# A change to a kernel

A Trainium2 kernel in Tile for eight cores. Each change is traced through the code before it is run; then its result is given, and at the end why.

## The inputs

From the reference program:

~~~python
kernel_name = 'mk_conv_preact_d1_conv_nhwc256_90a124'
_drawn_inputs = setup_float32
def setup_float32(seed: int = 0):
    np.random.seed(seed)
    _w = jnp.asarray
    def _rec_inputs():
        import jax
        import jax.numpy as jnp
        _gk = jax.random.key(0)
        x = -0.0003929 + 0.9999 * jax.random.normal(jax.random.fold_in(_gk, 1), (16, 64, 64, 256), jnp.float32)
        return x
    x = _rec_inputs()
    def _L0_conv_setup():
        import jax, jax.numpy as jnp
        import numpy as np
        B, H, W, C = (16, 64, 64, 256)
        key = jax.random.key(0)
        k1, k2, k3 = jax.random.split(key, 3)
        x = jax.random.normal(k1, (B, H, W, C), dtype=jnp.float32)
        W_qkv = jax.random.normal(k2, (C, 3 * C), dtype=jnp.float32) / np.sqrt(C)
        W_out = jax.random.normal(k3, (C, C), dtype=jnp.float32) / np.sqrt(C)
        b_out = jnp.zeros((C,), dtype=jnp.float32)
        return {'x': x, 'W_qkv': W_qkv, 'W_out': W_out, 'b_out': b_out}
    _L0_conv_all = _L0_conv_setup()
    _L0_conv_in = {k: v for k, v in _L0_conv_all.items() if k in ('W_qkv', 'W_out', 'b_out', )}
    del _L0_conv_all
    return {
        "x": x,
        "L0_conv_W_qkv": _L0_conv_in["W_qkv"],
        "L0_conv_W_out": _L0_conv_in["W_out"],
        "L0_conv_b_out": _L0_conv_in["b_out"],
    }
def setup_float32(seed=0):
    import zlib
    import numpy as np
    out = dict(_drawn_inputs(seed))
    spreads = {'L0_conv_b_out': (0.0, 0.1)}
    factors = {}
    for name, (base, spread) in spreads.items():
        noise = np.random.default_rng([zlib.crc32(name.encode()), seed]).standard_normal(out[name].shape)
        drawn = base * np.exp(spread * noise) if base else spread * noise
        out[name] = jnp.asarray(drawn.astype(out[name].dtype))
    for name, factor in factors.items():
        out[name] = (out[name] * factor).astype(out[name].dtype)
    return out
def setup_inputs():
    return {k: jnp.asarray(v).astype(jnp.bfloat16) for k, v in setup_float32(0).items()}
~~~

## The kernel

This version passes the check below.

~~~python
import ml_dtypes
import numpy as np
from concourse import bass, mybir
from concourse.libnrt import PhysicalAddress, logical_to_physical_core_id
from concourse.replica_groups import get_dma_mask_from_physical
GROUPS = [list(range(8))]
WAVES = [4, 4, 2, 2, 2]
LAND = 6
BF = mybir.dt.bfloat16
F32 = mybir.dt.float32
ALU = mybir.AluOpType
ACTF = mybir.ActivationFunctionType
WARM = 10
def _order():
    o = []
    for s in """tr00 tr01 stat0 weights tr10 tr11 bprep0 k00 k01 bpreq0 stat1 t00 t01 send0
        bprep1 k10 k11 bpreq1 t10 t11 send1
        c10 tr20 c20 tr21 c30 tr22 c40 f00 f01 c11 tr23 c21 stat2 c31 tr30 c41 f10 f11
        bprep2 k20 k21 t20 k22 t21 k23 t22 bpreq2 t23 send2 tr31 tr32 tr33 stat3 c12 tr40 c22 tr41 c32 tr42 c42 f20 f21 f22 f23
        bprep3 k30 k31 t30 k32 t31 k33 t32 bpreq3 t33 send3 tr43 stat4 c13 bprep4 c23 k40 c33 k41 c43 f30 t40 k42 f31 t41 k43 f32 t42 f33 t43
        bpreq4 send4 c14 c24 c34 c44 f40 f41 f42 f43""".split():
        if s == "weights":
            o.append((s,))
            continue
        s = s.replace("bpreq", "bprep2_").replace("bprep2_", "B")
        if s[0] == "B":
            o.append(("bprep2", int(s[1:])))
        elif s[:2] in ("c1", "c2", "c3", "c4"):
            o.append((s[:2], int(s[2])))
        elif s[:2] == "tr":
            o.append(("tr", int(s[2]), int(s[3])))
        elif s[:4] == "stat" or s[:4] == "send":
            o.append((s[:4], int(s[4])))
        elif s[:5] == "bprep":
            o.append(("bprep", int(s[5])))
        else:
            o.append((s[0], int(s[1]), int(s[2])))
    return o
ORDER = _order()
def input_shard_spec():
    return {}
def _phys(arm, rank):
    chip0 = arm.logical - arm.logical % 8
    return logical_to_physical_core_id(chip0 + rank, arm.node_id_4, trn_type="TRN2")
def kernel(tc, ins, outs):
    nc = tc.nc
    x = ins["x"]
    out = outs[0]
    xrows = x.rearrange("b h w c -> (b h w) c")
    orows = out.rearrange("b h w c -> (b h w) c")
    pid = nc.sync.partition_id()
    gs = sorted({g for g in WAVES})
    ident_np = np.eye(128, dtype=np.float32).astype(ml_dtypes.bfloat16)
    g_np = np.kron(np.eye(16), np.ones((8, 8)) / 8.0).astype(np.float32)
    sel_np = np.zeros((8, 32, 4 * len(gs)), np.float32)
    for gi, g in enumerate(gs):
        for p in range(8):
            for r in range(8):
                if r // g == p // g:
                    for s in range(4):
                        sel_np[p, r * 4 + s, gi * 4 + s] = 1.0 / g
    ident_d = nc.inline_tensor(ident_np, name="ident_c")
    g_d = nc.inline_tensor(g_np, name="gmat_c")
    sel_d = nc.inline_tensor(sel_np.reshape(8 * 32, 4 * len(gs)), name="sel_c")
    waves = []
    b0 = 0
    for g in WAVES:
        waves.append((g, b0, 4096 // g, 8 // g))
        b0 += 8 // g
    assert b0 == 16
    wave_first = []
    n = 0
    for g, b, n_w, nch in waves:
        wave_first.append(n)
        n += nch
    nw = len(waves)
    E = mybir.EngineType
    with (
        tc.sbuf_pool(name="const", bufs=1) as cp,
        tc.sbuf_pool(name="xp", bufs=16) as xp,
        tc.sbuf_pool(name="wp", bufs=2) as wp,
        tc.sbuf_pool(name="ep", bufs=2) as ep,
        tc.sbuf_pool(name="op", bufs=3) as op,
        tc.psum_pool(name="pt", bufs=2) as pt,
        tc.psum_pool(name="pm", bufs=2) as pm,
        tc.psum_pool(name="pT", bufs=1) as pT,
    ):
        stl = [cp.tile([32, 128], F32, name=f"stl{w}") for w in range(nw)]
        tls = [
            cp.tile([128, g - 1, 2, 257], BF, name=f"tl{w}") if g > 1 else None
            for w, (g, b, n_w, nch) in enumerate(waves)
        ]
        lands = [cp.tile([128, 7, 1024], BF, name=f"land{i}") for i in range(LAND)]
        shared = [t[:] for t in (*stl, *(t for t in tls if t is not None), *lands)]
        xn, xT = [], []
        ident = cp.tile([128, 128], BF, name="ident")
        gmat = cp.tile([128, 128], F32, name="gmat")
        wqkv = cp.tile([128, 2, 768], BF, name="wqkv")
        wout = cp.tile([128, 2, 256], BF, name="wout")
        sel = cp.tile([32, 4 * len(gs)], F32, name="sel")
        bout = cp.tile([1, 256], BF, name="bout")
        ones = cp.tile([128, 512], BF, name="ones")
        ident2 = cp.tile([128, 2, 256], BF, name="ident2")
        wqT = cp.tile([128, 2, 256], BF, name="wqT")
        wvT = cp.tile([128, 2, 256], BF, name="wvT")
        wvo = cp.tile([128, 2, 256], BF, name="wvo")
        wqs = cp.tile([128, 256], F32, name="wqs")
        def load_chunk(w, k):
            g, b, n_w, nch = waves[w]
            t = xp.tile([128, 4, 258], BF, name="xn")
            src = xrows[bass.ds(pid * n_w + (b * 4096 + k * 512), 512), :]
            nc.sync.dma_start(out=t[:, :, 0:256], in_=src.rearrange("(p t) c -> p t c", t=4))
            nc.gpsimd.memset(t[:, :, 256:257], 1.0)
            xn.append(t)
        def loads():
            nc.scalar.dma_start(out=ident[:], in_=ident_d[:, :])
            for k in range(waves[0][3]):
                load_chunk(0, k)
            nc.scalar.dma_start(out=gmat[:], in_=g_d[:, :])
            nc.scalar.dma_start(out=wqkv[:], in_=ins["L0_conv_W_qkv"].rearrange("(c p) d -> p c d", p=128))
            nc.sync.dma_start(out=sel[:], in_=sel_d[bass.ds(pid * 32, 32), :])
            nc.scalar.dma_start(out=wout[:], in_=ins["L0_conv_W_out"].rearrange("(c p) d -> p c d", p=128))
            nc.scalar.dma_start(out=bout[:], in_=ins["L0_conv_b_out"].rearrange("(o c) -> o c", o=1))
            for w in range(1, nw):
                for k in range(waves[w][3]):
                    load_chunk(w, k)
            nc.gpsimd.memset(ident2[:], 0.0)
            for c in range(2):
                nc.gpsimd.tensor_copy(ident2[:, c, c * 128 : (c + 1) * 128], ident[:])
        def warm():
            nc.vector.memset(ones[:], 1.0)
            ps = pt.tile([128, 512], F32, name="ptx")
            for i in range(WARM):
                nc.tensor.matmul(ps[:], lhsT=ones[:, 0:128], rhs=ones[:], start=True, stop=True)
        def weights():
            for off, dst in ((0, wqT), (512, wvT)):
                ps = pt.tile([128, 2, 256], BF, name="ptx")
                for dc in range(2):
                    for cc in range(2):
                        nc.tensor.transpose(
                            ps[:, dc, cc * 128 : (cc + 1) * 128],
                            wqkv[:, cc, off + dc * 128 : off + (dc + 1) * 128],
                            ident[:],
                        )
                nc.scalar.copy(dst[:], ps[:])
            ps = pt.tile([128, 2, 256], F32, name="ptx")
            for cc in range(2):
                for ec in range(2):
                    nc.tensor.matmul(
                        ps[:, cc, :], lhsT=wvT[:, ec, cc * 128 : (cc + 1) * 128], rhs=wout[:, ec, :],
                        start=ec == 0, stop=ec == 1,
                    )
            nc.scalar.copy(wvo[:], ps[:])
            ps = pt.tile([128, 2, 256], F32, name="ptx")
            for dc in range(2):
                nc.tensor.matmul(ps[:, 0, :], lhsT=ones[:, 0:128], rhs=wqT[:, dc, :], start=dc == 0, stop=dc == 1)
            nc.scalar.copy(wqs[:], ps[:, 0, :])
        bss = {}
        st_w = {}
        def tr(w, k):
            g, b, n_w, nch = waves[w]
            if k == 0:
                bss[w] = wp.tile([128, 2, nch, 6], F32, name="bs")
            t = xn[wave_first[w] + k]
            ps = pt.tile([128, 2, 512], BF, name="ptx")
            for j in range(4):
                for cc in range(2):
                    nc.tensor.transpose(
                        ps[:, cc, j * 128 : (j + 1) * 128], t[:, j, cc * 128 : (cc + 1) * 128], ident[:]
                    )
            tt = xp.tile([128, 2, 512], BF, name="xT")
            nc.scalar.copy(tt[:], ps[:])
            xT.append(tt)
            for cc in range(2):
                nc.vector.bn_stats(bss[w][:, cc, k, :], tt[:, cc, :])
        def stat(w):
            st = wp.tile([128, 2, 2], F32, name="st")
            sq = wp.tile([128, 2], F32, name="sq")
            for cc in range(2):
                nc.vector.bn_aggr(st[:, cc, :], bss[w][:, cc, :, :].rearrange("p k s -> p (k s)"))
            nc.vector.tensor_tensor(sq[:], st[:, :, 0], st[:, :, 0], ALU.mult)
            nc.vector.tensor_tensor(st[:, :, 1], st[:, :, 1], sq[:], ALU.add)
            ps = pt.tile([4, 128], F32, name="ptx")
            nc.tensor.matmul(ps[:], lhsT=st[:].rearrange("p c s -> p (c s)"), rhs=gmat[:], start=True, stop=True)
            stx = wp.tile([4, 128], F32, name="stx")
            nc.vector.tensor_copy(stx[:], ps[:])
            inc = cc_.remote_dma_broadcast_einops(
                stl[w][:], stx[:], remote_sem=sem_st[w], repeat="R p f -> S (R p) f"
            )
            cc_.wait_inc(sem_st[w], inc, acquire=[stl[w][:]])
        def bprep(w):
            gi = gs.index(waves[w][0])
            ps = pt.tile([128, 2, 2], F32, name="ptx")
            nc.tensor.matmul(
                ps[:].rearrange("p c s -> p (c s)"), lhsT=stl[w][:], rhs=sel[:, gi * 4 : gi * 4 + 4],
                start=True, stop=True,
            )
            gst = wp.tile([128, 2, 2], F32, name="gst")
            nc.vector.tensor_copy(gst[:], ps[:])
            nm = wp.tile([128, 2], F32, name="nm")
            a = wp.tile([128, 2], F32, name="a")
            nc.vector.tensor_tensor(a[:], gst[:, :, 0], gst[:, :, 0], ALU.mult)
            nc.vector.tensor_tensor(a[:], gst[:, :, 1], a[:], ALU.subtract)
            nc.vector.tensor_scalar(a[:], a[:], 0.0, 1e-5, ALU.max, ALU.add)
            nc.scalar.activation(a[:], a[:], ACTF.Ln)
            nc.scalar.activation(a[:], a[:], ACTF.Exp, scale=-0.5)
            wk = wp.tile([128, 2, 256], BF, name="wk")
            for cc in range(2):
                nc.vector.tensor_scalar(wk[:, cc, :], wqkv[:, cc, 256:512], a[:, cc : cc + 1], None, ALU.mult)
            nc.vector.tensor_scalar(nm[:], gst[:, :, 0], -1.0, None, ALU.mult)
            st_w[w] = dict(gst=gst, nm=nm, a=a, wk=wk)
        def bprep2(w):
            d = st_w[w]
            nm, a, gst = d["nm"], d["a"], d["gst"]
            bw = wp.tile([128, 2, 256], F32, name="bw")
            mbc = wp.tile([128, 2, 2, 128], BF, name="mbc")
            for cc in range(2):
                nc.vector.tensor_scalar(
                    bw[:, cc, :], wqs[:], nm[:, cc : cc + 1], a[:, cc : cc + 1], ALU.mult, ALU.mult
                )
                nc.vector.tensor_scalar(mbc[:, 0, cc, :], ones[:, 0:128], nm[:, cc : cc + 1], None, ALU.mult)
                nc.vector.tensor_scalar(mbc[:, 1, cc, :], ones[:, 0:128], gst[:, cc, 0:1], None, ALU.mult)
            d.update(bw=bw, mbc=mbc)
        es = {}
        def kmm(w, k):
            tt, wk = xT[wave_first[w] + k], st_w[w]["wk"]
            kp = pm.tile([128, 4, 256], F32, name="mm")
            for j in range(4):
                for cc in range(2):
                    nc.tensor.matmul(
                        kp[:, j, :], lhsT=tt[:, cc, j * 128 : (j + 1) * 128], rhs=wk[:, cc, :],
                        start=cc == 0, stop=cc == 1,
                    )
            e = ep.tile([128, 4, 256], BF, name="e")
            nc.scalar.activation(e[:], kp[:], ACTF.Exp)
            es[w, k] = e
        def tmm(w, k):
            nch = waves[w][3]
            if k == 0:
                st_w[w]["T"] = pT.tile([128, 2, 512], F32, name="T")
            T, e, t = st_w[w]["T"], es[w, k], xn[wave_first[w] + k]
            for j in range(4):
                for dc in range(2):
                    nc.tensor.matmul(
                        T[:, dc, 0:257], lhsT=e[:, j, dc * 128 : (dc + 1) * 128], rhs=t[:, j, 0:257],
                        start=k == 0 and j == 0, stop=k == nch - 1 and j == 3,
                        skip_group_check=True,
                    )
        def tsend(w):
            g = waves[w][0]
            T, tl = st_w[w]["T"], tls[w]
            if g == 1:
                return
            tx = wp.tile([128, 2, 257], BF, name="tx")
            nc.vector.tensor_copy(tx[:, 0, :], T[:, 0, 0:257])
            nc.scalar.copy(tx[:, 1, :], T[:, 1, 0:257])
            for arm in tc.SwitchCoreId([E.Pool], n=256):
                r = arm.logical % 8
                base = r - r % g
                for d in range(1, g):
                    ph = _phys(arm, base + (r + d) % g)
                    pa = PhysicalAddress.from_phys(ph, node_id=arm.node_id_4)
                    cc_.remote_dma(
                        tl[:, d - 1, :, :], tx[:], remote_sem=sem_t[w], pid=pa.pnc, routing_id=pa.rid,
                        dma_engine_mask=get_dma_mask_from_physical(arm.pa.phys, ph),
                    )
            cc_.wait_inc(sem_t[w], 16 * (g - 1), acquire=[tl[:]])
            st_w[w]["tx"] = tx
        def c1(w):
            g = waves[w][0]
            d = st_w[w]
            tl = tls[w]
            T = pT.tile([128, 2, 512], F32, name="T")
            for i in range(g):
                for dc in range(2):
                    nc.tensor.matmul(
                        T[:, dc, 0:257], lhsT=ident[:], rhs=d["tx"][:, dc, :] if i == 0 else tl[:, i - 1, dc, :],
                        start=i == 0, stop=i == g - 1, skip_group_check=True,
                    )
            rc = wp.tile([128, 2], F32, name="rc")
            nc.vector.reciprocal(rc[:], T[:, :, 256])
            tn = wp.tile([128, 2, 256], BF, name="tn")
            nc.vector.tensor_scalar(tn[:, 0, :], T[:, 0, 0:256], rc[:, 0:1], None, ALU.mult)
            nc.scalar.activation(tn[:, 1, :], T[:, 1, 0:256], ACTF.Copy, scale=rc[:, 1:2])
            d["tn"] = tn
        def c2(w):
            d = st_w[w]
            ps = pt.tile([128, 2, 256], F32, name="ptx")
            for cc in range(2):
                for dc in range(2):
                    nc.tensor.matmul(
                        ps[:, cc, :], lhsT=d["tn"][:, dc, cc * 128 : (cc + 1) * 128], rhs=wqT[:, dc, :],
                        start=dc == 0, stop=dc == 1,
                    )
            rt = wp.tile([128, 2, 256], BF, name="rt")
            for cc in range(2):
                nc.vector.scalar_tensor_tensor(
                    rt[:, cc, :], ps[:, cc, :], d["a"][:, cc : cc + 1], d["bw"][:, cc, :], ALU.mult, ALU.add
                )
            d["rt"] = rt
        def c3(w):
            d = st_w[w]
            ps = pt.tile([128, 2, 256], F32, name="ptx")
            for qc in range(2):
                for cc in range(2):
                    nc.tensor.matmul(
                        ps[:, qc, :], lhsT=d["rt"][:, cc, qc * 128 : (qc + 1) * 128], rhs=wvo[:, cc, :],
                        start=cc == 0, stop=cc == 1,
                    )
            m2 = wp.tile([128, 2, 256], BF, name="m2")
            for qc in range(2):
                nc.vector.scalar_tensor_tensor(
                    m2[:, qc, :], ps[:, qc, :], d["a"][:, qc : qc + 1], ident2[:, qc, :], ALU.mult, ALU.add
                )
            d["m2"] = m2
        def c4(w):
            d = st_w[w]
            mbc, m2 = d["mbc"], d["m2"]
            ps = pt.tile([128, 256], F32, name="ptx")
            nc.tensor.matmul(ps[:], lhsT=ones[0:1, 0:128], rhs=bout[:], start=True, stop=False)
            for qc in range(2):
                nc.tensor.matmul(ps[:], lhsT=mbc[:, 1, qc, :], rhs=ident2[:, qc, :], start=False, stop=False)
            for qc in range(2):
                nc.tensor.matmul(ps[:], lhsT=mbc[:, 0, qc, :], rhs=m2[:, qc, :], start=False, stop=qc == 1)
            bias = wp.tile([128, 1, 256], F32, name="bias")
            nc.scalar.copy(bias[:, 0, :], ps[:])
            d["bias"] = bias
        def fin(w, k):
            g, b, n_w, nch = waves[w]
            d = st_w[w]
            tt = xT[wave_first[w] + k]
            fp = pm.tile([128, 4, 256], F32, name="mm")
            for j in range(4):
                for cc in range(2):
                    nc.tensor.matmul(
                        fp[:, j, :], lhsT=tt[:, cc, j * 128 : (j + 1) * 128], rhs=d["m2"][:, cc, :],
                        start=cc == 0, stop=cc == 1,
                    )
            mine = op.tile([128, 1024], BF, name="mine")
            nc.vector.tensor_tensor(
                mine[:].rearrange("p (t c) -> p t c", t=4), fp[:], d["bias"][:].to_broadcast([128, 4, 256]), ALU.add
            )
            i = wave_first[w] + k
            land = lands[i % LAND]
            s = sem_o[i]
            if i >= LAND:
                up = cc_.remote_sem_update_broadcast(sem_f[i - LAND], release=[land[:]])
                cc_.wait_inc(sem_f[i - LAND], up.ins.remote_sem_inc(), acquire_for_writing=[land[:]], block_collective=True)
            for arm in tc.SwitchCoreId([E.Pool], n=256):
                r = arm.logical % 8
                if r == 0:
                    cc_.wait_entry_barrier(synchronizes=[land[:]])
                    cc_.wait_inc(s, 7 * 8, acquire=[land[:]])
                    continue
                root = _phys(arm, 0)
                mask = get_dma_mask_from_physical(arm.pa.phys, root)
                if mask == 0xFFFF:
                    mask = 0x5555 if r % 2 else 0xAAAA
                pa = PhysicalAddress.from_phys(root, node_id=arm.node_id_4)
                cc_.remote_dma(
                    land[:, r - 1, :], mine[:], remote_sem=s, pid=pa.pnc, routing_id=pa.rid, dma_engine_mask=mask,
                )
            region = orows[b * 4096 : b * 4096 + 8 * n_w, :].rearrange(
                "(r k p t) c -> k p r (t c)", r=8, k=nch, p=128, t=4
            )
            with tc.If(pid == 0):
                nc.sync.dma_start(out=region[k][:, 0:1, :], in_=mine[:].rearrange("p (o f) -> p o f", o=1))
                nc.sync.dma_start(out=region[k][:, 1:8, :], in_=land[:])
        nc.scalar.preload_act_table_set("natural_log_exp_and_others")
        n_f = 16 - LAND
        with (
            tc.collective(replica_groups=GROUPS, shared_outs=shared, sems=2 * nw + 16 + n_f) as cc_,
            tc.manual_schedule(engines={E.PE, E.DVE, E.Activation}),
        ):
            sem_st = cc_.sems[0:nw]
            sem_t = cc_.sems[nw : 2 * nw]
            sem_o = cc_.sems[2 * nw : 2 * nw + 16]
            sem_f = cc_.sems[2 * nw + 16 :]
            loads()
            warm()
            for name, *args in ORDER:
                {"tr": tr, "stat": stat, "weights": weights, "bprep": bprep, "bprep2": bprep2, "k": kmm, "t": tmm,
                 "send": tsend, "c1": c1, "c2": c2, "c3": c3, "c4": c4, "f": fin}[name](*args)
~~~

## The check

Each version is built for the chip and then run in the instruction-level simulator with its race detector on. The run must end, and the outputs must be finite and agree with the reference within bounds. A version can fail by a data race, a semaphore race, a deadlock, NaN or inf, wrong values, a read of memory that it has not written, or a refusal by the build. The simulator fills memory that was never written with NaN and refuses most reads of bytes that still belong to an earlier tile. Tile gives a tile its slot at its first write; tiles of one tag take their slots in the order in which the code first writes them, while other ready work may be reordered; a deadlock over slots is found when the kernel is built. The race detector takes semaphore waits and drains, with what follows from them, as order. Queue order serves between TensorE's matmuls and transposes, except in the row-tile case below; on another engine it does not order a compute instruction's write after an earlier compute instruction's read, whatever the distance. It also counts as data races, when nothing orders them, two engines on one PSUM bank and 32-partition quadrant, reads included; two matmuls from different row tiles of one tiling mode into one bank and quadrant; and two Pool instructions in which different Q7 cores both read or both write the same 16 partitions, the cores being counted from each operand's start partition. A wait on an engine's compute instruction covers its earlier compute instructions. Most reads of SBUF or PSUM bytes last written under another tensor's name are refused, padding included.

## Change 1, to the kernel above

~~~diff
--- before.py
+++ after.py
@@ -1,3 +1,4 @@
+import re
 import ml_dtypes
 import numpy as np
 from concourse import bass, mybir
@@ -5,36 +6,26 @@
 from concourse.replica_groups import get_dma_mask_from_physical
 GROUPS = [list(range(8))]
 WAVES = [4, 4, 2, 2, 2]
-LAND = 6
+LAND = 7
 BF = mybir.dt.bfloat16
 F32 = mybir.dt.float32
 ALU = mybir.AluOpType
 ACTF = mybir.ActivationFunctionType
-WARM = 10
+WARM = 8
 def _order():
     o = []
-    for s in """tr00 tr01 stat0 weights tr10 tr11 bprep0 k00 k01 bpreq0 stat1 t00 t01 send0
-        bprep1 k10 k11 bpreq1 t10 t11 send1
-        c10 tr20 c20 tr21 c30 tr22 c40 f00 f01 c11 tr23 c21 stat2 c31 tr30 c41 f10 f11
-        bprep2 k20 k21 t20 k22 t21 k23 t22 bpreq2 t23 send2 tr31 tr32 tr33 stat3 c12 tr40 c22 tr41 c32 tr42 c42 f20 f21 f22 f23
-        bprep3 k30 k31 t30 k32 t31 k33 t32 bpreq3 t33 send3 tr43 stat4 c13 bprep4 c23 k40 c33 k41 c43 f30 t40 k42 f31 t41 k43 f32 t42 f33 t43
-        bpreq4 send4 c14 c24 c34 c44 f40 f41 f42 f43""".split():
-        if s == "weights":
-            o.append((s,))
-            continue
-        s = s.replace("bpreq", "bprep2_").replace("bprep2_", "B")
-        if s[0] == "B":
-            o.append(("bprep2", int(s[1:])))
-        elif s[:2] in ("c1", "c2", "c3", "c4"):
-            o.append((s[:2], int(s[2])))
-        elif s[:2] == "tr":
-            o.append(("tr", int(s[2]), int(s[3])))
-        elif s[:4] == "stat" or s[:4] == "send":
-            o.append((s[:4], int(s[4])))
-        elif s[:5] == "bprep":
-            o.append(("bprep", int(s[5])))
-        else:
-            o.append((s[0], int(s[1]), int(s[2])))
+    for s in """d0 d1 warm tr00 tr01 stat0 weights d2 tr10 tr11 stat1 d3 d4 d5 bprep0 k00 k01 t00 t01 send0 bpreq0 tr20 bprep1
+        k10 tr21 c10 k11 c20 t10 c30 t11 f00 f01 c40 send1 o00 o01 bpreq1
+        tr22 tr23 stat2 c11 tr30 c21 tr31 c31 bprep2 k20 f10 f11 c41 o10 o11 bpreq2
+        k21 t20 k22 t21 k23 t22 t23 send2 tr32 tr33 stat3 c12 tr40 c22 tr41 c32 tr42 f20 f21 c42 o20 o21
+        bprep3 bpreq3 k30 k31 t30 k32 t31 k33 t32 t33 send3 f22 f23 o22 o23 tr43 stat4 c13 c23 c33 bprep4 bpreq4
+        k40 k41 t40 k42 t41 k43 t42 t43 send4 f30 f31 c43 o30 o31 f32 f33 o32 o33
+        c14 c24 c34 f40 f41 c44 o40 o41 f42 f43 o42 o43""".split():
+        m = re.fullmatch(r"(warm|weights|stat|send|bprep|bpreq|tr|c|[ktfod])(\d*)", s)
+        name, digits = m.groups()
+        if name == "c":
+            name, digits = "c" + digits[0], digits[1:]
+        o.append((name, *(int(d) for d in digits)))
     return o
 ORDER = _order()
 def input_shard_spec():
@@ -77,7 +68,7 @@
     E = mybir.EngineType
     with (
         tc.sbuf_pool(name="const", bufs=1) as cp,
-        tc.sbuf_pool(name="xp", bufs=16) as xp,
+        tc.sbuf_pool(name="xp", bufs=12) as xp,
         tc.sbuf_pool(name="wp", bufs=2) as wp,
         tc.sbuf_pool(name="ep", bufs=2) as ep,
         tc.sbuf_pool(name="op", bufs=3) as op,
@@ -108,25 +99,29 @@
         def load_chunk(w, k):
             g, b, n_w, nch = waves[w]
             t = xp.tile([128, 4, 258], BF, name="xn")
+            nc.gpsimd.memset(t[:, :, 255:257], 1.0)
             src = xrows[bass.ds(pid * n_w + (b * 4096 + k * 512), 512), :]
             nc.sync.dma_start(out=t[:, :, 0:256], in_=src.rearrange("(p t) c -> p t c", t=4))
-            nc.gpsimd.memset(t[:, :, 256:257], 1.0)
             xn.append(t)
-        def loads():
-            nc.scalar.dma_start(out=ident[:], in_=ident_d[:, :])
-            for k in range(waves[0][3]):
-                load_chunk(0, k)
-            nc.scalar.dma_start(out=gmat[:], in_=g_d[:, :])
-            nc.scalar.dma_start(out=wqkv[:], in_=ins["L0_conv_W_qkv"].rearrange("(c p) d -> p c d", p=128))
-            nc.sync.dma_start(out=sel[:], in_=sel_d[bass.ds(pid * 32, 32), :])
-            nc.scalar.dma_start(out=wout[:], in_=ins["L0_conv_W_out"].rearrange("(c p) d -> p c d", p=128))
-            nc.scalar.dma_start(out=bout[:], in_=ins["L0_conv_b_out"].rearrange("(o c) -> o c", o=1))
-            for w in range(1, nw):
-                for k in range(waves[w][3]):
-                    load_chunk(w, k)
-            nc.gpsimd.memset(ident2[:], 0.0)
-            for c in range(2):
-                nc.gpsimd.tensor_copy(ident2[:, c, c * 128 : (c + 1) * 128], ident[:])
+        def load(i):
+            if i == 0:
+                load_chunk(0, 0)
+                load_chunk(0, 1)
+                nc.scalar.dma_start(out=ident[:], in_=ident_d[:, :])
+                nc.scalar.dma_start(out=gmat[:], in_=g_d[:, :])
+                nc.gpsimd.memset(ident2[:], 0.0)
+                for c in range(2):
+                    nc.gpsimd.tensor_copy(ident2[:, c, c * 128 : (c + 1) * 128], ident[:])
+            elif i == 1:
+                load_chunk(1, 0)
+                load_chunk(1, 1)
+                nc.sync.dma_start(out=sel[:], in_=sel_d[bass.ds(pid * 32, 32), :])
+                nc.scalar.dma_start(out=wqkv[:], in_=ins["L0_conv_W_qkv"].rearrange("(c p) d -> p c d", p=128))
+                nc.scalar.dma_start(out=wout[:], in_=ins["L0_conv_W_out"].rearrange("(c p) d -> p c d", p=128))
+                nc.scalar.dma_start(out=bout[:], in_=ins["L0_conv_b_out"].rearrange("(o c) -> o c", o=1))
+            elif i >= 3:
+                for k in range(waves[i - 1][3]):
+                    load_chunk(i - 1, k)
         def warm():
             nc.vector.memset(ones[:], 1.0)
             ps = pt.tile([128, 512], F32, name="ptx")
@@ -172,7 +167,7 @@
             nc.scalar.copy(tt[:], ps[:])
             xT.append(tt)
             for cc in range(2):
-                nc.vector.bn_stats(bss[w][:, cc, k, :], tt[:, cc, :])
+                nc.vector.bn_stats(bss[w][:, cc, k, :], ps[:, cc, :])
         def stat(w):
             st = wp.tile([128, 2, 2], F32, name="st")
             sq = wp.tile([128, 2], F32, name="sq")
@@ -196,9 +191,9 @@
                 start=True, stop=True,
             )
             gst = wp.tile([128, 2, 2], F32, name="gst")
-            nc.vector.tensor_copy(gst[:], ps[:])
             nm = wp.tile([128, 2], F32, name="nm")
             a = wp.tile([128, 2], F32, name="a")
+            nc.vector.tensor_copy(gst[:], ps[:])
             nc.vector.tensor_tensor(a[:], gst[:, :, 0], gst[:, :, 0], ALU.mult)
             nc.vector.tensor_tensor(a[:], gst[:, :, 1], a[:], ALU.subtract)
             nc.vector.tensor_scalar(a[:], a[:], 0.0, 1e-5, ALU.max, ALU.add)
@@ -325,6 +320,7 @@
             bias = wp.tile([128, 1, 256], F32, name="bias")
             nc.scalar.copy(bias[:, 0, :], ps[:])
             d["bias"] = bias
+        fps = {}
         def fin(w, k):
             g, b, n_w, nch = waves[w]
             d = st_w[w]
@@ -336,6 +332,11 @@
                         fp[:, j, :], lhsT=tt[:, cc, j * 128 : (j + 1) * 128], rhs=d["m2"][:, cc, :],
                         start=cc == 0, stop=cc == 1,
                     )
+            fps[w, k] = fp
+        def out_chunk(w, k):
+            g, b, n_w, nch = waves[w]
+            d = st_w[w]
+            fp = fps[w, k]
             mine = op.tile([128, 1024], BF, name="mine")
             nc.vector.tensor_tensor(
                 mine[:].rearrange("p (t c) -> p t c", t=4), fp[:], d["bias"][:].to_broadcast([128, 4, 256]), ALU.add
@@ -370,14 +371,13 @@
         n_f = 16 - LAND
         with (
             tc.collective(replica_groups=GROUPS, shared_outs=shared, sems=2 * nw + 16 + n_f) as cc_,
-            tc.manual_schedule(engines={E.PE, E.DVE, E.Activation}),
+            tc.manual_schedule(engines={E.PE, E.DVE, E.Activation, E.Pool}),
         ):
             sem_st = cc_.sems[0:nw]
             sem_t = cc_.sems[nw : 2 * nw]
             sem_o = cc_.sems[2 * nw : 2 * nw + 16]
             sem_f = cc_.sems[2 * nw + 16 :]
-            loads()
-            warm()
             for name, *args in ORDER:
-                {"tr": tr, "stat": stat, "weights": weights, "bprep": bprep, "bprep2": bprep2, "k": kmm, "t": tmm,
-                 "send": tsend, "c1": c1, "c2": c2, "c3": c3, "c4": c4, "f": fin}[name](*args)
+                {"d": load, "warm": warm, "tr": tr, "stat": stat, "weights": weights, "bprep": bprep, "bpreq": bprep2,
+                 "k": kmm, "t": tmm, "send": tsend, "c1": c1, "c2": c2, "c3": c3, "c4": c4, "f": fin,
+                 "o": out_chunk}[name](*args)
~~~

### Trace

1. The hunks, in order.
- `import re`; `LAND` 6 to 7, `WARM` 10 to 8. Seven `land` tiles, index `i % LAND`, `n_f = 9`.
- `_order`: a new order string and a regex parser; loads `d0..d5`, `warm` and `o` steps join it.
- `xp` goes from 16 to 12 slots, for tags `xn` and `xT`.
- `load_chunk`: the memset covers 255:257 and precedes the DMA.
- `loads` is split into `load(i)`.
- `bn_stats` reads `ps` (PSUM) instead of `tt`.
- `bprep`: the `tensor_copy` into `gst` moves below two tile() calls.
- `fin` is split into `fin` and `out_chunk`, with `fps` carrying the PSUM tile.
- `manual_schedule` gains `E.Pool`; the dispatch table changes.

2. Parser. `d0` gives ("d", 0), `warm` gives ("warm",), `tr00` gives ("tr", 0, 0). `c10` matches `c` with digits "10" and becomes ("c1", 0). `bpreq0` goes to `bprep2`. `t00` cannot match `tr`, so it falls to the class and gives ("t", 0, 0). Every name is a key of the table. `d2` meets no branch and does nothing.

3. Chunk numbering. `WAVES = [4,4,2,2,2]` gives nch 2, 2, 4, 4, 4, so there are 16 chunks. `d0` makes chunks 0-1, `d1` 2-3, `d3` 4-7 (wave 2), `d4` 8-11 (wave 3), `d5` 12-15 (wave 4). This is also the order of `wave_first`, so `xn` indices are right.

4. Memset overlap. Does column 255 lose data? The memset on Pool writes 255 and 256, then the DMA writes 0:256, a write after a write on a tracked tile, so the DMA waits. Column 255 ends with x and column 256 with 1.0. `rhs=t[:, j, 0:257]` reads written bytes only.

5. Space. Per partition `xn` is 2064 B and `xT` 2048 B. Four fewer slots of each frees over 16 KB; a seventh `land` adds 7*1024*2 = 14336 B. The total falls.

6. `xn` slots, the main question. There are 12 slots. `d0`, `d1`, `d3` and `d4` fill all twelve with chunks 0-11. `d5` stands before `bprep0 k00 k01 t00 t01 send0`. Chunk 12's first write is now `nc.gpsimd.memset(t[:, :, 255:257], 1.0)`, on Pool, and it needs a released `xn`.
- The last reader of chunk 0 is `tmm(0,0)` (`rhs=t[:, j, 0:257]`), of chunk 1 `tmm(0,1)`. Chunks 2 and 3 end at `t10` and `t11`; the rest end at `t20` and later.
- Chunks 12 and 13 can take the slots freed by `t00` and `t01`.
- Chunk 14 needs a third release, at the earliest `t10` (or `t11`).

7. Can `t00` and `t01` run while Pool sits at chunk 12's memset? They need `e`, from `k00`, from `wk`, from `bprep0`, from `stl[0]`. The broadcast for that is issued in `stat(0)`, which is traced before `d3..d5`. `stat1` too is before `d5`. So nothing behind the memset is needed, and chunks 12 and 13 get their slots on every core.

8. Can `t10` run while Pool sits at chunk 14's memset? PE is under `manual_schedule`, and the PE order reads `k10 tr21 c10 k11 c20 t10`. So `c10` precedes `t10` on PE.
- `c1(0)` has matmuls with `rhs=... tl[:, i - 1, dc, :]` for i = 1..3. Those bytes come from the other cores, under `cc_.wait_inc(sem_t[w], 16 * (g - 1), acquire=[tl[:]])`, which is 48 for g = 4.
- The writers are the `cc_.remote_dma` calls in `tsend(0)`, inside `tc.SwitchCoreId([E.Pool], n=256)`. They run on Pool and are traced at `send0`, after `d5`.
- With `E.Pool` now in the manual set, Pool's instructions keep the code's order, so `send0` lies behind the memsets of chunks 12-15.

9. The chain for one core: memset of chunk 14 waits for `t10`; `t10` is behind `c10` on PE; `c10` waits for `tl0`; `tl0` waits for `send0` on Pool; `send0` is behind the memset of chunk 14. All eight cores run the same order, so no peer's send arrives either. Is there another slot? Chunks 4-13 end still later, at `t20` or after, which are also behind `c10` on PE. The cycle is closed even without the peers, since the builder sees `c10` depend on the acquire placed after `send0`.

10. Did the old code escape it? It had 16 `xn` slots, so no load ever waited for a release, and Pool was not in the manual set. Both hunks remove that.

11. A second slot check, `xT`. `tr40` writes the thirteenth; it needs `xT[0]`, whose last reader is `f00`, earlier on PE. `tr43` needs `xT[3]`, read last by `f11`, also earlier. No cycle there.

12. `mm` with the split `fin`. Two slots of two banks each. `f00 f01` hold both until `o00 o01`, and only `c40` and `send1` lie between, neither taking `mm`. In `k20 f10 f11 c41 o10 o11`, `f11` needs `k20`'s tile, released by its Exp. The later pairs `f20 f21`, `f22 f23`, `f30 f31`, `f32 f33`, `f40 f41`, `f42 f43` each reach their `o` before another `mm`.

13. `pT` has one slot: `send0` reads T of wave 0 before `c10` takes it, and `t10` comes after `c10`'s readers. `wp` third uses: `a` in `bprep2` follows `c30`; `mbc` in `bpreq2` follows `c40`; `m2` in `c32` follows `f01` and `c40`. All close.

14. `bn_stats` from `ps`: VectorE may read PSUM at any dtype, as the Trainium skill states on its PSUM page. ScalarE copies the same bank, and two engines there collide, but both accesses are on one tile, whose same-bank pairs Tile orders.

15. Weighing. Steps 8 and 9 show a cycle fixed by the written orders of PE and Pool and the count of twelve slots; it does not depend on timing. It rests on the manual schedule keeping code order on Pool, as its name and the hand-written order imply. The other changes close. The forecast is a slot deadlock, found when the kernel is built, at the first write of chunk 14's `xn`.

Verdict before the run: it deadlocks (chance of passing: 7 in 100).

### Result

The version deadlocked.

~~~text
concourse.bass_interp.DeadlockException: Deadlock detected!
Tile xn_316 (needed by I-317, InstMemset from kernel.py::102) is waiting for a slot of tag 'xn' (without tag= or offset=, a tile's tag is its name) of pool 'xp' (bufs=12); all of that tag's slots are held by xn_166, xn_169, xn_286, xn_289, xn_292, xn_295, xn_298, xn_301, xn_304, xn_307, xn_310, xn_313.
If the tiles on a line above must be live at the same time, raise bufs= for their tag or give some of them another tag.
Core 0, ins I-318, InstDMACopy from kernel.py::104 deadlocked waiting for instruction I-317, InstMemset from kernel.py::102 to complete in instruction I-318
Core 0, ins I-320, InstMemset from kernel.py::102 deadlocked waiting for instruction I-317, InstMemset from kernel.py::102 to start in instruction I-320
Core 0, ins I-321, InstDMACopy from kernel.py::104 deadlocked waiting for instruction I-320, InstMemset from kernel.py::102 to complete in instruction I-321
Core 0, ins I-321, InstDMACopy from kernel.py::104 deadlocked waiting for instruction I-318, InstDMACopy from kernel.py::104 to start in instruction I-321
Core 0, ins I-379, BassTileSwitchBlock from kernel.py::252 deadlocked waiting for instruction I-320, InstMemset from kernel.py::102 to start in instruction I-379
Core 0, ins I-1148, InstRemoteWaitInc from kernel.py::262 deadlocked waiting for instruction I-1048, InstRemoteDMAHostgenTriggerAnt from kernel.py::258 to start in instruction I-1148
Core 0, ins I-1148, InstRemoteWaitInc from kernel.py::262 deadlocked waiting for instruction I-595, InstRemoteDMAHostgenTriggerAnt from kernel.py::258 to start in instruction I-1148
Core 0, ins I-1148, InstRemoteWaitInc from kernel.py::262 deadloc
~~~

## Trying a fix

Steps 8 and 9 found it. xn_316 is chunk 14; xn_310 and xn_313 are chunks 12 and 13, and xn_166 and xn_169, chunks 2 and 3, await t10 and t11. Moving d5 behind send1 gives every load a released slot and keeps bufs=12.

~~~diff
--- before.py
+++ after.py
@@ -15,6 +15,6 @@
 def _order():
     o = []
-    for s in """d0 d1 warm tr00 tr01 stat0 weights d2 tr10 tr11 stat1 d3 d4 d5 bprep0 k00 k01 t00 t01 send0 bpreq0 tr20 bprep1
-        k10 tr21 c10 k11 c20 t10 c30 t11 f00 f01 c40 send1 o00 o01 bpreq1
+    for s in """d0 d1 warm tr00 tr01 stat0 weights d2 tr10 tr11 stat1 d3 d4 bprep0 k00 k01 t00 t01 send0 bpreq0 tr20 bprep1
+        k10 tr21 c10 k11 c20 t10 c30 t11 f00 f01 c40 send1 d5 o00 o01 bpreq1
         tr22 tr23 stat2 c11 tr30 c21 tr31 c31 bprep2 k20 f10 f11 c41 o10 o11 bpreq2
         k21 t20 k22 t21 k23 t22 t23 send2 tr32 tr33 stat3 c12 tr40 c22 tr41 c32 tr42 f20 f21 c42 o20 o21
~~~

At d5, chunks 0 to 3 have had their last reads at t00, t01, t10 and t11, all before send1, so four slots serve chunks 12 to 15. Their first reader, tr40, comes later. No tile or byte is added, and chunk order stays. The xT, mm, T and wp slots close in the written order. The remaining risk is a race or a slot fault hidden by the build stop, perhaps around the split output step. Chance of passing: 85 in 100.

The patched version passed the check.

The pass confirms that the cycle over `xn` slots is gone and that no second fault stood behind it for the check; the patched version was not run on a chip. The patch cures the fault. It gives up the early place of the last four loads, whose memsets now follow `send1` on Pool. By the code, `d5` right after `send0` would also close, since `c10` then has its sends; no run tested that place.

## Why change 1 failed

The rule comes from the message and the code: on Pool, now in the manual set, each instruction starts after the one written before it, and a tile takes a slot at its first write. So a first write on Pool may not wait for a release that needs a later Pool instruction. Before the change, 16 slots meant that no load waited for a release, and Pool was not in the manual set.

On a chip. The build stops while the instructions are being ordered, so no program exists and nothing reaches a chip.

The trace in hindsight. The forecast was right, in the kind of failure and in the chunk. Steps 6 to 9 decided it, and they hold.

Step 15 rested on a guess, that the manual schedule keeps code order on Pool. The message settles it: I-379 waits for I-320 to start, and I-320 waits for I-317. The failing build could say nothing of the closures in steps 11 to 14; the pass of the patched version bears them out, with only `d5` moved. That version keeps the 12 `xn` slots, the Pool entry and the `bn_stats` from PSUM, though no run tested any of these alone.

To carry over. When a change cuts a pool's slots or fixes an engine's order, count at each first write how many slots have been released. If the engine that makes the first write keeps the code's order, then check whether any release it waits for depends on an instruction, such as a remote send, written later on that same engine.
